# A change to a kernel

A Trainium2 kernel in raw Bass. Each change is traced through the code before it is run; then its result is given, and at the end why.

## The inputs

From the reference program:

~~~python
kernel_name = 'mk_macaron_d1_jaxref_r8_f81ab6'
~~~

The reference program's inputs, by name, type and shape:

~~~text
L0_attn_x: float32 [2, 1024, 128]
L0_attn_ln_g: float32 [2, 128]
L0_attn_ln_b: float32 [2, 128]
L0_attn_W_in: float32 [2, 256, 128]
L0_attn_b_in: float32 [2, 256]
L0_attn_W_h: float32 [2, 128, 128]
L0_attn_b_h: float32 [2, 128]
L0_attn_W_out: float32 [2, 128, 128]
L0_attn_b_out: float32 [2, 128]
L0_ffn_gate_w: float32 [8, 128]
L0_ffn_expert_gate: float32 [8, 352, 128]
L0_ffn_expert_up: float32 [8, 352, 128]
L0_ffn_expert_down: float32 [8, 128, 352]
L0_ffn_shared_gate: float32 [352, 128]
L0_ffn_shared_up: float32 [352, 128]
L0_ffn_shared_down: float32 [128, 352]
~~~

## The kernel

This version passes the check below. Parts that the changes do not touch are left out, as marked.

~~~python
from contextlib import ExitStack
import concourse.bass as bass
from concourse import mybir
F32 = mybir.dt.float32
F16 = mybir.dt.float16
U32 = mybir.dt.uint32
ALU = mybir.AluOpType
ACT = mybir.ActivationFunctionType
AX = mybir.AxisListType
P = 128
STEPS = 64
SEQS = 2
TOK = STEPS * SEQS
LAYERS = 2
EXPERTS = 8
FFNS = 1 + EXPERTS
START = (13, 24)
HALVES = 2 * STEPS
LEAD_HI, LEAD_LO = 3, 1
JOB0 = -15
SILU, MULTIPLY, DOWN = 4, dict(a=5, b=6), dict(a=8, b=9)
WEIGH, ACCUMULATE = dict(a=10, b=11), dict(a=11, b=12)
BASE_P0, BASE_P1, BASE_P2, BASE_FB, BASE_FA = 0, 27, 50, 55, 90
EPS = 1e-5
GUARD = 1e-20
X_SCALE = 16.0
W_SCALE = 64.0
UNSCALE = 1.0 / (X_SCALE * W_SCALE)
IN1 = dict(
    dve=["stats_x", "moments_x", "y", "stats_y", "moments_y", "normed"],
    pool=["eps_x", "rstd_x", "biased", "eps_y", "rstd_y", "gate", "saved"],
    pe=["turned", "projected"],
    act=["affine", "gate_tanh"])
IN2 = dict(
    dve=["y", "stats_y", "moments_y", "normed"],
    pool=["biased", "eps_y", "rstd_y", "gate"],
    pe=["read_out", "turned", "projected"],
    act=["affine", "gate_tanh"])
JOIN = dict(dve=["y", "x"], pool=[], pe=["read_out"], act=[])
FFN_IN = dict(
# ... lines 41 to 47 left out
    def __init__(self, n):
        self.static = n
    def parity(self, d):
        return (self.static + d) % 2
    def tile(self, d):
        return self.static + d
    def active(self, d, tiles):
        return 0 <= self.static + d < tiles
    def count(self, per, d, c, layer=0):
        return max(per * (self.static + d) + c, 0)
class Stage:
    def __init__(self, steps, sems):
        self.steps, self.sem = steps, sems
    def past(self, win, eng, step, d):
        steps = self.steps[eng]
        return win.count(len(steps), d, steps.index(step) + 1)
def macaron(nc, x, ln_g, ln_b, w_in, b_in, b_vh, b_h_row, w_h, w_out, b_out, gate_w, expert_gate,
            expert_up, expert_down, shared_gate, shared_up, shared_down, out):
    T = x.shape[1]
    TILES = T // STEPS
    F = shared_down.shape[0]
    CHUNKS = -(-F // P)
    CH = [min(P, F - c * P) for c in range(CHUNKS)]
    JOBS = FFNS * CHUNKS
    FIRST, LAST = -2, TILES + 2
    with ExitStack() as ctx:
        def sb(name, shape, dt=F32):
            return ctx.enter_context(nc.sbuf_tensor(name, shape, dt))
        def sem(name):
            return ctx.enter_context(nc.semaphore(name))
# ... lines 78 to 81 left out
        wi = sb("wi", [P, LAYERS, 2 * P])
        wh = sb("wh", [P, LAYERS, P])
        wo = sb("wo", [P, LAYERS, P])
# ... lines 85 to 92 left out
        ones = sb("ones", [P, TOK])
# ... lines 94 to 107 left out
        y0b = [sb(f"y0b{q}", [TOK, P]) for q in range(2)]
        y1b = [sb(f"y1b{q}", [TOK, P]) for q in range(2)]
        y0 = sb("y0", [TOK, P])
        y1 = sb("y1", [TOK, P])
        y2 = sb("y2", [TOK, P])
        hist = [[sb(f"hist{l}{q}", [P, TOK, 5]) for q in range(2)] for l in range(LAYERS)]
        gates = [[sb(f"gates{l}{q}", [P, TOK, 5]) for q in range(2)] for l in range(LAYERS)]
        u_tanh = [sb(f"u_tanh{l}", [P, TOK]) for l in range(LAYERS)]
        xn = [sb(f"xn{l}", [TOK, P]) for l in range(LAYERS)]
        xaT = [sb(f"xaT{l}", [P, TOK]) for l in range(LAYERS)]
# ... lines 118 to 127 left out
        zb = [[ctx.enter_context(nc.psum_tensor(f"zb{l}{q}", [P, 512], F32)) for q in range(2)]
              for l in range(LAYERS)]
        gu = [ctx.enter_context(nc.psum_tensor(f"gu{q}", [P, 2, 2 * TOK], F32)) for q in range(2)]
        dn = [ctx.enter_context(nc.psum_tensor(f"dn{q}", [P, 512], F32)) for q in range(2)]
        w_loaded = sem("w_loaded")
        gw_loaded = sem("gw_loaded")
        G_PARTS = [(0, 1)] + [(e, min(e + 2, FFNS)) for e in range(1, FFNS, 2)]
        D_PARTS = [(0, 1)] + [(e, min(e + 4, FFNS)) for e in range(1, FFNS, 4)]
# ... lines 136 to 138 left out
        out_stored = sem("out_stored")
        consts_dve = sem("consts_dve")
        consts_pool = sem("consts_pool")
        POOL_CONSTS = 17
        hi_made = sem("hi_made")
        lo_made = sem("lo_made")
        z_ready = [sem(f"z_ready{l}") for l in range(LAYERS)]
        c_ready = [sem(f"c_ready{l}") for l in range(LAYERS)]
        h_ready = [sem(f"h_ready{l}") for l in range(LAYERS)]
        gu_ready = sem("gu_ready")
        silu_ready = sem("silu_ready")
        hid_ready = {h: sem(f"hid_ready_{h}") for h in "ab"}
        dn_ready = sem("dn_ready")
        weighted_ready = {h: sem(f"weighted_ready_{h}") for h in "ab"}
        acc_done = {h: sem(f"acc_done_{h}") for h in "ab"}
        def stage(name, steps):
            return Stage(steps, {e: sem(f"{name}_{e}") for e, s in steps.items() if s})
        in1, in2, join = stage("in1", IN1), stage("in2", IN2), stage("join", JOIN)
        ffn_in = {h: stage(f"ffn_in_{h}", FFN_IN) for h in "ab"}
        block = ctx.enter_context(nc.Block())
        def windows(run, first=FIRST):
            for n in range(first, LAST + 1):
                run(Window(n))
        def rnn_step(win, l, slot):
            d = -l if slot >= START[l] else -1 - l
            return (d, (slot - START[l]) % STEPS) if win.active(d, TILES) else None
        begin = [JOB0 + j * HALVES // JOBS for j in range(JOBS)]
        def jobs_at(win, k, lag):
            for w in range(2):
                if k - w * HALVES - lag in begin and halves(win, w):
                    yield begin.index(k - w * HALVES - lag), w, halves(win, w)
        def splits_at(win, k, lead):
            if win.static in (-2, -1):
                for e in range(FFNS):
                    if begin[max(e * CHUNKS - lead, 0)] == k + (win.static + 1) * HALVES:
                        yield e
        def wide(win, w, e):
            n = win.static + w
            return 0 <= n <= TILES or n == TILES + 1 and e < FFNS // 2 + 1
        def halves(win, w):
            return [(h, d) for h, d in (("a", w + 1), ("b", w - 3)) if win.active(d, TILES)]
        def span(on):
            return slice(0 if on[0][0] == "a" else TOK, 2 * TOK if on[-1][0] == "b" else TOK)
        def at_step(buf, t):
            return buf[:, SEQS * t:SEQS * (t + 1), :].rearrange("p s c -> p (s c)")
        cols = {"a": slice(0, TOK), "b": slice(TOK, 2 * TOK)}
        rows = [slice(e * F + c * P, e * F + c * P + CH[c]) for e in range(FFNS) for c in range(CHUNKS)]
        @block.sync
        def _(sp):
            def window(win):
                d = 2
                if win.active(d, TILES):
                    sp.wait_ge(acc_done["a"], win.count(FFNS, 0, 1))
                    sp.wait_ge(ffn_in["a"].sem["dve"], ffn_in["a"].past(win, "dve", "normed", d - 1))
                    for s in range(SEQS):
                        t = win.tile(d)
                        src = x[s, bass.ds(t * STEPS, STEPS), :]
                        sp.dma_start(x0[win.parity(d)][s:TOK:SEQS, :], src)\
                          .then_inc(x_loaded, 16)
                d = -3
                if win.active(d, TILES):
                    sp.wait_ge(acc_done["b"], win.count(FFNS, d, FFNS))
                    sp.wait_ge(out_stored, win.count(32, d, 0))
                    for s in range(SEQS):
                        t = win.tile(d)
                        dst = out[s, bass.ds(t * STEPS, STEPS), :]
                        sp.dma_start(dst, acc_b[win.parity(d)][s:TOK:SEQS, :])\
                          .then_inc(out_stored, 16)
# ... lines 207 to 209 left out
            def load_gate_up(n):
                a, b = G_PARTS[n]
                for g, shared, routed in ((0, shared_gate, expert_gate), (1, shared_up, expert_up)):
                    src = shared if n == 0 else routed[:, (a - 1) * F:(b - 1) * F]
                    sp.dma_start(w32[g][:, a * F:b * F], src).then_inc(g_loaded[n], 16)
# ... lines 215 to 246 left out
        def _(pool):
            pool.memset(ident[:], 0.0).then_inc(consts_pool, 1)
            pool.memset(minus_half[:], -0.5).then_inc(consts_pool, 1)
            pool.memset(euler[:], 2.718281828459045).then_inc(consts_pool, 1)
            pool.iota(experts[:], pattern=[[1, EXPERTS]], base=0, channel_multiplier=0,
                      allow_small_or_imprecise_dtypes=True).then_inc(consts_pool, 1)
            pool.wait_ge(consts_pool, 4)
            pool.affine_select(out=ident[:], in_=ident[:], compare_op=ALU.not_equal, fill=1.0,
                               base=0, pattern=[[-1, P]], channel_multiplier=1)\
                .then_inc(consts_pool, 1)
            for l in range(LAYERS):
                for q in range(2):
                    pool.memset(gates[l][q][:], 0.0).then_inc(consts_pool, 1)
            for q in range(2):
                pool.memset(hidden[q][:, cols["b"]], 0.0).then_inc(consts_pool, 1)
                pool.memset(xs[q][:, :, cols["b"]], 0.0).then_inc(consts_pool, 1)
            pool.wait_ge(consts_pool, 13)
            for l in range(LAYERS):
                for q in range(2):
                    pool.memset(gates[l][q][:, :, 1], 1.0).then_inc(consts_pool, 1)
            pool.wait_ge(consts_pool, POOL_CONSTS)
            def rstd(win, stg, name, d, moments, suffix=""):
                pool.wait_ge(stg.sem["dve"], stg.past(win, "dve", moments, d))
                pool.tensor_scalar(ve[name][:], mv[name][:, 1:2], EPS, None, ALU.add).then_inc(stg.sem["pool"], 1)
                pool.wait_ge(stg.sem["pool"], stg.past(win, "pool", "eps" + suffix, d))
                pool.tensor_tensor(rs[name][:], ve[name][:], minus_half[:], ALU.pow).then_inc(stg.sem["pool"], 1)
            def gate_less_one(win, stg, l, d):
                q = win.parity(d)
                pool.wait_ge(stg.sem["act"], stg.past(win, "act", "gate_tanh", d))
                pool.tensor_scalar(gates[l][q][:, :, 2], u_tanh[l][:], 0.5, -0.5, ALU.mult, ALU.add).then_inc(stg.sem["pool"], 1)
            def route(win, h, k, base, d, q):
                stg, r = ffn_in[h], rt[h]
                if k == base + 19:
                    pool.wait_ge(stg.sem["dve"], stg.past(win, "dve", "top_logit", d))
                    pool.tensor_scalar(r["shifted"][:], r["logits"][:], r["top"][:, 0:1], None,
                                       ALU.subtract).then_inc(stg.sem["pool"], 1)
                    pool.wait_ge(stg.sem["pool"], stg.past(win, "pool", "shifted", d))
                    pool.tensor_tensor(r["exps"][:], euler[:], r["shifted"][:], ALU.pow).then_inc(stg.sem["pool"], 1)
                if k == base + 27:
                    pool.wait_ge(stg.sem["dve"], stg.past(win, "dve", "inv_total", d))
                    pool.tensor_scalar(r["probs"][:], r["exps"][:], r["inv"][:], None, ALU.mult).then_inc(stg.sem["pool"], 1)
                if k == base + 29:
                    pool.wait_ge(stg.sem["dve"], stg.past(win, "dve", "top_probs", d))
                    pool.tensor_tensor(r["pair"][:], r["ptop"][:, 0:1], r["ptop"][:, 1:2], ALU.add).then_inc(stg.sem["pool"], 1)
                    pool.wait_ge(stg.sem["pool"], stg.past(win, "pool", "pair", d))
                    pool.tensor_scalar(r["guarded"][:], r["pair"][:], GUARD, None, ALU.add).then_inc(stg.sem["pool"], 1)
                if k == base + 33:
                    pool.wait_ge(stg.sem["dve"], stg.past(win, "dve", "inv_pair", d))
                    pool.tensor_scalar(r["weights"][:], r["ptop"][:, 0:2], r["ipair"][:], 0.5,
                                       ALU.mult, ALU.mult).then_inc(stg.sem["pool"], 1)
                    pool.tensor_copy(r["index_f"][:], r["index"][:, 0:2]).then_inc(stg.sem["pool"], 1)
                    pool.wait_ge(stg.sem["pool"], stg.past(win, "pool", "index_f", d))
                    for n, name in enumerate(("first", "second")):
                        pool.tensor_scalar(r[name][:], experts[:], r["index_f"][:, n:n + 1],
                                           r["weights"][:, n:n + 1], ALU.is_equal, ALU.mult).then_inc(stg.sem["pool"], 1)
                    pool.wait_ge(stg.sem["pool"], stg.past(win, "pool", "second", d))
                    pool.tensor_tensor(comb[h][q][:], r["first"][:], r["second"][:], ALU.add).then_inc(stg.sem["pool"], 1)
# ... lines 304 to 314 left out
            def in_1(win, k, d):
                if k == BASE_P0 and win.static == 0:
                    pool.wait_ge(w_loaded, 16 * 10)
                if k == BASE_P0 + 2:
                    rstd(win, in1, "x", d, "moments_x", "_x")
                if k == BASE_P0 + 8:
                    pool.wait_ge(in1.sem["dve"], in1.past(win, "dve", "y", d))
                    pool.tensor_tensor(y0b[win.parity(d)][:], y0[:], bo[:, 0, :], ALU.add).then_inc(in1.sem["pool"], 1)
                if k == BASE_P0 + 10:
                    rstd(win, in1, "y0", d, "moments_y", "_y")
                if k == BASE_P0 + 23:
                    gate_less_one(win, in1, 0, d)
                if k == BASE_P2 + 6:
                    pool.wait_ge(join.sem["dve"], join.past(win, "dve", "x", d - 2))
                    pool.tensor_copy(x1[win.parity(d)][:], acc_a[win.parity(d)][:]).then_inc(in1.sem["pool"], 1)
            def in_2(win, k, d):
                if k == BASE_P1 + 4:
                    pool.wait_ge(in2.sem["dve"], in2.past(win, "dve", "y", d))
                    pool.tensor_tensor(y1b[win.parity(d)][:], y1[:], bo[:, 1, :], ALU.add).then_inc(in2.sem["pool"], 1)
                if k == BASE_P1 + 6:
                    rstd(win, in2, "y1", d, "moments_y", "_y")
                if k == BASE_P1 + 20:
                    gate_less_one(win, in2, 1, d)
            def window(win):
                for k in range(HALVES):
                    for h in "ab":
                        for j, w, on in jobs_at(win, k, ACCUMULATE[h]):
                            for hh, d in on:
                                if hh == h and j % CHUNKS == CHUNKS - 1:
                                    accumulate(win, h, w, d, j // CHUNKS)
                    if win.active(0, TILES):
                        in_1(win, k, 0)
                    if win.active(-1, TILES):
                        in_2(win, k, -1)
                    for h, base, d in (("b", BASE_FB, -2), ("a", BASE_FA, 2)):
                        if win.active(d, TILES):
                            if k == base + 2:
                                rstd(win, ffn_in[h], "f" + h, d, "moments")
                            route(win, h, k, base, d, win.parity(1))
            windows(window)
        @block.scalar
        def _(act):
            def split_high(e):
                for n, (a, b) in enumerate(G_PARTS):
                    if e == a:
                        act.wait_ge(g_loaded[n], 32)
                for g in range(2):
                    act.activation(w_hi[g][:, e * F:(e + 1) * F], w32[g][:, e * F:(e + 1) * F],
                                   ACT.Copy, scale=W_SCALE).then_inc(hi_made, 1)
            def drive_in(win, stg, l, k, base, d):
                q = win.parity(d)
                if k == base:
                    act.wait_ge(stg.sem["pe"], stg.past(win, "pe", "turned", d))
                    act.activation(xaT[l][:], zb[l][q][:, 3 * TOK:4 * TOK], ACT.Identity,
                                       scale=lng[:, l:l + 1], bias=lnb[:, l:l + 1]).then_inc(stg.sem["act"], 1)
                if k == base + 5:
                    act.wait_ge(stg.sem["pe"], stg.past(win, "pe", "projected", d))
                    act.activation(u_tanh[l][:], zb[l][q][:, TOK:2 * TOK], ACT.Tanh, scale=0.5,
                                       bias=half_bu[:, l:l + 1]).then_inc(stg.sem["act"], 1)
            def ffn_input(win, h, k, base, d, bank):
                stg = ffn_in[h]
                if k == base + 12:
                    act.wait_ge(stg.sem["pe"], stg.past(win, "pe", "turned", d))
                    act.activation(xs[win.parity(1)][:, 0, cols[h]], bank[:, 3 * TOK:4 * TOK],
                                       ACT.Copy, scale=X_SCALE).then_inc(stg.sem["act"], 1)
                if k == base + 13:
                    act.activation(fT[h][:], bank[:, 3 * TOK:4 * TOK], ACT.Copy).then_inc(stg.sem["act"], 1)
                if k == base + 17:
                    act.wait_ge(stg.sem["pe"], stg.past(win, "pe", "logits", d))
                    act.activation(rt[h]["logits"][:], bank[:, 2 * TOK:2 * TOK + EXPERTS],
                                       ACT.Copy).then_inc(stg.sem["act"], 1)
            def weigh(win, h, w, d, e):
                act.wait_ge(dn_ready, win.count(FFNS, w + 1, e + 1))
                if e == 1:
                    act.wait_ge(ffn_in[h].sem["pool"], ffn_in[h].past(win, "pool", "mix", d))
                act.wait_ge(acc_done[h], win.count(FFNS, d, e))
                weight = 0.5 if e == 0 else comb[h][win.parity(w)][:, e - 1:e]
                act.activation(weighted[h][:], dn[win.parity(w + e)][:, cols[h]], ACT.Copy,
                               scale=weight).then_inc(weighted_ready[h], 1)
            def window(win):
                if win.static == 0:
                    act.wait_ge(consts_dve, 4)
                for k in range(HALVES):
                    l = k % 2
                    for e in splits_at(win, k, LEAD_HI):
                        split_high(e)
                    at = rnn_step(win, l, k // 2)
                    if at:
                        d, t = at
                        act.wait_ge(z_ready[l], win.count(STEPS, d, t + 1, l))
                        z = zb[l][win.parity(d)][:, SEQS * t:SEQS * (t + 1)]
                        pd, pt = (d, t - 1) if t else (d - 1, STEPS - 1)
                        act.activation(
                            hist[l][win.parity(pd)][:, SEQS * pt:SEQS * (pt + 1), 3:5],
                            z.unsqueeze(2).to_broadcast([P, SEQS, 2]), ACT.Tanh, scale=-1.0)\
                           .then_inc(c_ready[l], 1)
                    for h in "ab":
                        for j, w, on in jobs_at(win, k, WEIGH[h]):
                            for hh, d in on:
                                if hh == h and j % CHUNKS == CHUNKS - 1:
                                    weigh(win, h, w, d, j // CHUNKS)
                    for j, w, on in jobs_at(win, k, SILU):
                        n, c = CH[j % CHUNKS], span(on)
                        act.wait_ge(gu_ready, win.count(JOBS, w + 1, j + 1))
                        act.activation(silu[win.parity(w + j)][0:n, c], gu[win.parity(w + j)][0:n, 0, c], ACT.Silu,
                                       scale=UNSCALE).then_inc(silu_ready, 1)
                    if win.active(0, TILES):
                        drive_in(win, in1, 0, k, BASE_P0 + 16, 0)
                    if win.active(-1, TILES):
                        drive_in(win, in2, 1, k, BASE_P1 + 13, -1)
                    if win.active(-2, TILES):
                        ffn_input(win, "b", k, BASE_FB, -2, zb[1][win.parity(-2)])
                    if win.active(2, TILES):
                        ffn_input(win, "a", k, BASE_FA, 2, zb[0][win.parity(1)])
            windows(window)
        @block.vector
        def _(dve):
            for l in range(LAYERS):
                dve.memset(at_step(hist[l][1], STEPS - 1), 0.0)
            dve.memset(bv_row[:], 0.0).then_inc(consts_dve, 1)
            dve.memset(ones[:], 1.0).then_inc(consts_dve, 1)
            def biases():
                dve.wait_ge(w_loaded, 16 * 10)
                dve.tensor_scalar(half_bu[:], bu[:], 0.5, None, ALU.mult).then_inc(consts_dve, 1)
                dve.tensor_tensor(bv_row[0:1, :, :], bv_row[0:1, :, :], bh_row[:], ALU.add)\
                   .then_inc(consts_dve, 1)
            def normalise(dst, src, name):
                return dve.tensor_scalar(dst[:], src[:], mv[name][:, 0:1], rs[name][:, 0:1],
                                         ALU.subtract, ALU.mult)
            def in_1(win, k, d):
                if k == BASE_P0:
                    dve.wait_ge(acc_done["a"], win.count(FFNS, d, FFNS))
                    dve.bn_stats(st["x"][:], acc_a[win.parity(d)][:]).then_inc(in1.sem["dve"], 1)
                if k == BASE_P0 + 1:
                    dve.wait_ge(in1.sem["dve"], in1.past(win, "dve", "stats_x", d))
                    dve.bn_aggr(mv["x"][:], st["x"][:]).then_inc(in1.sem["dve"], 1)
                if k == BASE_P0 + 7:
                    dve.wait_ge(in1.sem["pool"], in1.past(win, "pool", "rstd_x", d))
                    normalise(y0, acc_a[win.parity(d)], "x").then_inc(in1.sem["dve"], 1)
                if k == BASE_P0 + 8:
                    dve.wait_ge(in1.sem["dve"], in1.past(win, "dve", "y", d))
                    dve.bn_stats(st["y0"][:], y0[:]).then_inc(in1.sem["dve"], 1)
                if k == BASE_P0 + 9:
                    dve.wait_ge(in1.sem["dve"], in1.past(win, "dve", "stats_y", d))
                    dve.bn_aggr(mv["y0"][:], st["y0"][:]).then_inc(in1.sem["dve"], 1)
                if k == BASE_P0 + 13:
                    dve.wait_ge(in1.sem["pool"], in1.past(win, "pool", "rstd_y", d))
                    normalise(xn[0], y0, "y0").then_inc(in1.sem["dve"], 1)
            def in_2(win, k, d):
                if k == BASE_P1 + 3:
                    dve.wait_ge(in2.sem["pe"], in2.past(win, "pe", "read_out", d))
                    dve.wait_ge(in1.sem["pool"], in1.past(win, "pool", "biased", d))
                    dve.tensor_tensor(y1[:], zb[1][win.parity(d)][:, 2 * TOK:3 * TOK],
                                      y0b[win.parity(d)][:], ALU.add).then_inc(in2.sem["dve"], 1)
                if k == BASE_P1 + 4:
                    dve.wait_ge(in2.sem["dve"], in2.past(win, "dve", "y", d))
                    dve.bn_stats(st["y1"][:], y1[:]).then_inc(in2.sem["dve"], 1)
                if k == BASE_P1 + 5:
                    dve.wait_ge(in2.sem["dve"], in2.past(win, "dve", "stats_y", d))
                    dve.bn_aggr(mv["y1"][:], st["y1"][:]).then_inc(in2.sem["dve"], 1)
                if k == BASE_P1 + 10:
                    dve.wait_ge(in2.sem["pool"], in2.past(win, "pool", "rstd_y", d))
                    normalise(xn[1], y1, "y1").then_inc(in2.sem["dve"], 1)
            def join_x(win, k, d):
                if k == BASE_P2 + 2:
                    dve.wait_ge(join.sem["pe"], join.past(win, "pe", "read_out", d))
                    dve.wait_ge(in2.sem["pool"], in2.past(win, "pool", "biased", d))
                    dve.tensor_tensor(y2[:], zb[1][win.parity(d)][:, 2 * TOK:3 * TOK],
                                      y1b[win.parity(d)][:], ALU.add).then_inc(join.sem["dve"], 1)
                if k == BASE_P2 + 3:
                    dve.wait_ge(join.sem["dve"], join.past(win, "dve", "y", d))
                    dve.wait_ge(in1.sem["pool"], in1.past(win, "pool", "saved", d))
                    dve.tensor_tensor(x2[win.parity(d)][:], y2[:], x1[win.parity(d)][:], ALU.add).then_inc(join.sem["dve"], 1)
            def ffn_input(win, h, k, base, d):
                stg, r, name = ffn_in[h], rt[h], "f" + h
# ... lines 490 to 525 left out
            def split_low(e):
                for g in range(2):
                    dve.wait_ge(hi_made, 2 * e + g + 1)
                    part = slice(e * F, (e + 1) * F)
                    dve.scalar_tensor_tensor(out=w_lo[g][:, part], in0=w32[g][:, part],
                                             scalar=W_SCALE, in1=w_hi[g][:, part], op0=ALU.mult,
                                             op1=ALU.subtract).then_inc(lo_made, 1)
            def multiply(win, h, w, j):
                n, c = CH[j % CHUNKS], cols[h]
                if h == halves(win, w)[0][0]:
                    dve.wait_ge(silu_ready, win.count(JOBS, w + 1, j + 1))
                dve.scalar_tensor_tensor(out=hidden[win.parity(w + j)][0:n, c], in0=gu[win.parity(w + j)][0:n, 1, c],
                                         scalar=UNSCALE, in1=silu[win.parity(w + j)][0:n, c], op0=ALU.mult,
                                         op1=ALU.mult).then_inc(hid_ready[h], 1)
            def window(win):
                for k in range(HALVES):
                    l = k % 2
                    for e in splits_at(win, k, LEAD_LO):
                        split_low(e)
                    if win.static == -1 and k == HALVES - 20:
                        biases()
                    at = rnn_step(win, l, k // 2)
                    if at:
                        d, t = at
                        q = win.parity(d)
                        pd, pt = (d, t - 1) if t else (d - 1, STEPS - 1)
                        dve.wait_ge(c_ready[l], win.count(STEPS, d, t + 1, l))
                        if t == 0:
                            dve.wait_ge((in1, in2)[l].sem["pool"], (in1, in2)[l].past(win, "pool", "gate", d))
                        dve.tensor_tensor_scan(
                            out=at_step(hist[l][q], t)[:, 0:8],
                            data0=at_step(gates[l][q], t)[:, 0:8],
                            data1=at_step(hist[l][win.parity(pd)], pt)[:, 2:10],
                            initial=0.0, op0=ALU.mult, op1=ALU.subtract).then_inc(h_ready[l], 1)
                    for h in "ab":
                        for j, w, on in jobs_at(win, k, MULTIPLY[h]):
                            for hh, d in on:
                                if hh == h:
                                    multiply(win, h, w, j)
                    if win.active(0, TILES):
                        in_1(win, k, 0)
                    if win.active(-1, TILES):
                        in_2(win, k, -1)
                    if win.active(-2, TILES):
                        join_x(win, k, -2)
                        ffn_input(win, "b", k, BASE_FB, -2)
                    if win.active(2, TILES):
                        ffn_input(win, "a", k, BASE_FA, 2)
            windows(window)
        @block.tensor
        def _(pe):
            pe.wait_ge(consts_pool, 5)
            def project(win, stg, l, k, base, d):
# ... lines 579 to 591 left out
                if k == base + 5:
                    pe.matmul(bank[:, TOK:2 * TOK], wi[:, l, 0:P], xaT[l][:], start=False, stop=True,
                                  skip_group_check=True).then_inc(stg.sem["pe"], 1)
            def read_out(win, stg, l, k, base, d):
                if k == base:
                    q = win.parity(d)
                    if l == 0:
                        pe.wait_ge(ffn_in["b"].sem["act"], ffn_in["b"].past(win, "act", "logits_copied", d - 2))
                    pe.wait_ge(h_ready[l], win.count(STEPS, d, STEPS, l))
                    pe.matmul(zb[1][q][:, 2 * TOK:3 * TOK], hist[l][q][:, :, 2], wo[:, l, :], start=True, stop=True,
                                  skip_group_check=True).then_inc(stg.sem["pe"], 1)
            def ffn_input(win, h, k, base, d, bank):
                stg = ffn_in[h]
                if k == base + 10:
                    pe.wait_ge(stg.sem["dve"], stg.past(win, "dve", "normed", d))
                    pe.transpose(bank[:, 3 * TOK:4 * TOK], fn[h][:], ident[:]).then_inc(stg.sem["pe"], 1)
                if k == base + 15:
                    pe.wait_ge(stg.sem["act"], stg.past(win, "act", "full", d))
                    if win.static == FIRST:
                        pe.wait_ge(gw_loaded, 16)
                    pe.matmul(bank[:, 2 * TOK:2 * TOK + EXPERTS], fT[h][:], gw[:], start=True,
                                  stop=True, skip_group_check=True).then_inc(stg.sem["pe"], 1)
            def last_of(win, w, early):
                pairs = (("a", w + 1), ("b", w - 3))
                return [(h, d) for h, d in pairs
                        if win.active(d, TILES) or (early and win.static + d == TILES)]
            def gate_or_up(win, on, w, j, g, passes):
                e, ch = divmod(j, CHUNKS)
                n, q = CH[ch], win.parity(w + j)
                c = slice(0, 2 * TOK) if wide(win, w, e) else span(on)
                src = xs[win.parity(w)]
                if g == 0 and 0 in passes:
                    for h, d in last_of(win, w, j < 2):
                        pe.wait_ge(hid_ready[h], win.count(JOBS, d, j - 1))
                    if j == 0:
                        for h, d in on:
                            pe.wait_ge(ffn_in[h].sem["dve"], ffn_in[h].past(win, "dve", "low", d))
                if win.static + w == -1 and 0 in passes:
                    pe.wait_ge(lo_made, 2 * e + 2)
                dst = gu[q][0:n, g, c]
                r = rows[j]
                products = ((w_hi, 0), (w_hi, 1), (w_lo, 0), (w_lo, 1))
                last = 2
                passes = [p for p in passes if p <= last]
                for p in passes:
                    part, low = products[p]
                    mm = pe.matmul(dst, part[g][:, r], src[:, low, c], start=(g == 0 and p == 0),
                                   stop=(p == last), skip_group_check=True)
                if g == 1 and last in passes:
                    mm.then_inc(gu_ready, 1)
            def down(win, on, w, j, h):
# ... lines 643 to 659 left out
                if ch == CHUNKS - 1 and h == last:
                    mm.then_inc(dn_ready, 1)
            def window(win):
                for k in range(HALVES):
                    l = k % 2
                    if win.static == -1 and k == HALVES - 20:
                        pe.wait_ge(w_loaded, 16 * 10)
                        pe.wait_ge(consts_dve, 4)
                        pe.wait_ge(consts_pool, POOL_CONSTS)
                    at = rnn_step(win, l, k // 2)
                    if at:
                        d, t = at
                        pd, pt = (d, t - 1) if t else (d - 1, STEPS - 1)
                        if t == 0:
                            pe.wait_ge((in1, in2)[l].sem["act"], (in1, in2)[l].past(win, "act", "gate_tanh", d))
                        pe.wait_ge(h_ready[l], win.count(STEPS, d, t, l))
                        z = zb[l][win.parity(d)][:, SEQS * t:SEQS * (t + 1)]
                        pe.matmul(z, wh[:, l, :], hist[l][win.parity(pd)][:, SEQS * pt:SEQS * (pt + 1), 2], start=False,
                                  stop=True, skip_group_check=True).then_inc(z_ready[l], 1)
                    for lag, g, passes in ((0, 0, (0,)), (1, 0, (1, 2, 3)), (2, 1, (0, 1)), (3, 1, (2,))):
                        for j, w, on in jobs_at(win, k, lag):
                            gate_or_up(win, on, w, j, g, passes)
                    for h in "ab":
                        for j, w, on in jobs_at(win, k, DOWN[h]):
                            down(win, on, w, j, h)
                    if win.active(0, TILES):
                        project(win, in1, 0, k, BASE_P0 + 15, 0)
                    if win.active(-1, TILES):
                        read_out(win, in2, 0, k, BASE_P1, -1)
                        project(win, in2, 1, k, BASE_P1 + 12, -1)
                    if win.active(-2, TILES):
                        read_out(win, join, 1, k, BASE_P2, -2)
                        ffn_input(win, "b", k, BASE_FB, -2, zb[1][win.parity(-2)])
                    if win.active(2, TILES):
                        ffn_input(win, "a", k, BASE_FA, 2, zb[0][win.parity(1)])
            windows(window)
def kernel(**inputs):
# ... lines 697 to 701 left out
    D = b_in.shape[1] // 2
    def turned(w):
        return w.transpose(2, 0, 1).reshape(w.shape[2], -1)
# ... lines 705 to 718 left out
    for name, v in arrays.items():
        maps[name] = np.ascontiguousarray(v)
        args.append(nc.dram_tensor(name, v.shape, mybir.dt.from_np(v.dtype), kind="ExternalInput").ap())
    args.append(nc.dram_tensor("out", a["L0_attn_x"].shape, F32, kind="ExternalOutput").ap())
# ... lines 723 to 726 left out
~~~

## The check

Each version is built for the chip and then run in the instruction-level simulator with its race detector on. The run must end, and the outputs must be finite and agree with the reference within bounds. A version can fail by a data race, a semaphore race, a deadlock, NaN or inf, wrong values, a read of memory that it has not written, or a refusal by the build. The simulator fills memory that was never written with NaN and refuses most reads of bytes that still belong to an earlier tile.

## Change 1, to the kernel above

~~~diff
--- before.py
+++ after.py
@@ -14,25 +14,35 @@
 LAYERS = 2
 EXPERTS = 8
 FFNS = 1 + EXPERTS
-START = (13, 24)
+START = (15, 28)
 HALVES = 2 * STEPS
 LEAD_HI, LEAD_LO = 3, 1
 JOB0 = -15
 SILU, MULTIPLY, DOWN = 4, dict(a=5, b=6), dict(a=8, b=9)
 WEIGH, ACCUMULATE = dict(a=10, b=11), dict(a=11, b=12)
-BASE_P0, BASE_P1, BASE_P2, BASE_FB, BASE_FA = 0, 27, 50, 55, 90
+BASE_P0, BASE_P1, BASE_P2, BASE_FB, BASE_FA = 0, 31, 58, 63, 90
 EPS = 1e-5
 GUARD = 1e-20
 X_SCALE = 16.0
 W_SCALE = 64.0
 UNSCALE = 1.0 / (X_SCALE * W_SCALE)
+H_SCALE = 16384.0
+H_GRID = H_SCALE / 2048
+ROUND = 1.5 * 2 ** 23 * H_GRID
+SLOTS = 10
+HI, LO = 4, 8
+Z_SCALE = H_SCALE * W_SCALE
+GATE_FLOOR = -1.0 + 2.0 ** -24
+PIECES = 4
 IN1 = dict(
-    dve=["stats_x", "moments_x", "y", "stats_y", "moments_y", "normed"],
+    dve=["stats_x", "moments_x", "y", "stats_y", "moments_y", "normed", "gate", "gate_h",
+         "inverse0", "inverse1", "inverse2", "inverse3"],
     pool=["eps_x", "rstd_x", "biased", "eps_y", "rstd_y", "gate", "saved"],
     pe=["turned", "projected"],
     act=["affine", "gate_tanh"])
 IN2 = dict(
-    dve=["y", "stats_y", "moments_y", "normed"],
+    dve=["y", "stats_y", "moments_y", "normed", "gate", "gate_h",
+         "inverse0", "inverse1", "inverse2", "inverse3"],
     pool=["biased", "eps_y", "rstd_y", "gate"],
     pe=["read_out", "turned", "projected"],
     act=["affine", "gate_tanh"])
@@ -110,8 +120,12 @@
         y0 = sb("y0", [TOK, P])
         y1 = sb("y1", [TOK, P])
         y2 = sb("y2", [TOK, P])
-        hist = [[sb(f"hist{l}{q}", [P, TOK, 5]) for q in range(2)] for l in range(LAYERS)]
-        gates = [[sb(f"gates{l}{q}", [P, TOK, 5]) for q in range(2)] for l in range(LAYERS)]
+        hist = [[sb(f"hist{l}{q}", [P, TOK, SLOTS], F16) for q in range(2)] for l in range(LAYERS)]
+        coef = [[sb(f"coef{l}{q}", [P, TOK, SLOTS]) for q in range(2)] for l in range(LAYERS)]
+        feed = [[sb(f"feed{l}{q}", [P, SEQS, SLOTS]) for q in range(2)] for l in range(LAYERS)]
+        wh16 = [sb(f"wh16_{n}", [P, LAYERS, P], F16) for n in ("hi", "lo")]
+        wo16 = [sb(f"wo16_{n}", [P, LAYERS, P], F16) for n in ("hi", "lo")]
+        gate2 = [sb(f"gate2_{l}", [P, TOK]) for l in range(LAYERS)]
         u_tanh = [sb(f"u_tanh{l}", [P, TOK]) for l in range(LAYERS)]
         xn = [sb(f"xn{l}", [TOK, P]) for l in range(LAYERS)]
         xaT = [sb(f"xaT{l}", [P, TOK]) for l in range(LAYERS)]
@@ -139,12 +153,15 @@
         out_stored = sem("out_stored")
         consts_dve = sem("consts_dve")
         consts_pool = sem("consts_pool")
-        POOL_CONSTS = 17
+        rnn_hi = sem("rnn_hi")
+        POOL_CONSTS = 17 + 4 * 7
+        DVE_CONSTS = 7
         hi_made = sem("hi_made")
         lo_made = sem("lo_made")
         z_ready = [sem(f"z_ready{l}") for l in range(LAYERS)]
         c_ready = [sem(f"c_ready{l}") for l in range(LAYERS)]
         h_ready = [sem(f"h_ready{l}") for l in range(LAYERS)]
+        fed = [sem(f"fed{l}") for l in range(LAYERS)]
         gu_ready = sem("gu_ready")
         silu_ready = sem("silu_ready")
         hid_ready = {h: sem(f"hid_ready_{h}") for h in "ab"}
@@ -180,7 +197,11 @@
         def span(on):
             return slice(0 if on[0][0] == "a" else TOK, 2 * TOK if on[-1][0] == "b" else TOK)
         def at_step(buf, t):
-            return buf[:, SEQS * t:SEQS * (t + 1), :].rearrange("p s c -> p (s c)")
+            return buf[:, SEQS * t:SEQS * (t + 1), :].rearrange("p s c -> p (s c)")[:, 0:SEQS * SLOTS - 1]
+        def feed_slots(l, t):
+            return feed[l][t % 2][:].rearrange("p s (a b) -> p s a b", a=2)
+        def state(l, q, t, slot):
+            return hist[l][q][:, SEQS * t:SEQS * (t + 1), slot]
         cols = {"a": slice(0, TOK), "b": slice(TOK, 2 * TOK)}
         rows = [slice(e * F + c * P, e * F + c * P + CH[c]) for e in range(FFNS) for c in range(CHUNKS)]
         @block.sync
@@ -254,26 +275,32 @@
             pool.affine_select(out=ident[:], in_=ident[:], compare_op=ALU.not_equal, fill=1.0,
                                base=0, pattern=[[-1, P]], channel_multiplier=1)\
                 .then_inc(consts_pool, 1)
-            for l in range(LAYERS):
-                for q in range(2):
-                    pool.memset(gates[l][q][:], 0.0).then_inc(consts_pool, 1)
             for q in range(2):
                 pool.memset(hidden[q][:, cols["b"]], 0.0).then_inc(consts_pool, 1)
                 pool.memset(xs[q][:, :, cols["b"]], 0.0).then_inc(consts_pool, 1)
-            pool.wait_ge(consts_pool, 13)
+            pool.wait_ge(consts_pool, 9)
             for l in range(LAYERS):
                 for q in range(2):
-                    pool.memset(gates[l][q][:, :, 1], 1.0).then_inc(consts_pool, 1)
+                    pool.memset(coef[l][q][:], 0.0).then_inc(consts_pool, 1)
+                    pool.memset(feed[l][q][:], 0.0).then_inc(consts_pool, 1)
+            pool.wait_ge(consts_pool, 17)
+            for l in range(LAYERS):
+                for q in range(2):
+                    for slot, value in ((1, -1.0 / H_SCALE), (3, 1.0), (4, 1.0), (5, -1.0),
+                                        (7, -H_SCALE)):
+                        pool.memset(coef[l][q][:, :, slot], value).then_inc(consts_pool, 1)
+                    for slot, value in ((3, ROUND), (4, -ROUND)):
+                        pool.memset(feed[l][q][:, :, slot], value).then_inc(consts_pool, 1)
             pool.wait_ge(consts_pool, POOL_CONSTS)
             def rstd(win, stg, name, d, moments, suffix=""):
                 pool.wait_ge(stg.sem["dve"], stg.past(win, "dve", moments, d))
                 pool.tensor_scalar(ve[name][:], mv[name][:, 1:2], EPS, None, ALU.add).then_inc(stg.sem["pool"], 1)
                 pool.wait_ge(stg.sem["pool"], stg.past(win, "pool", "eps" + suffix, d))
                 pool.tensor_tensor(rs[name][:], ve[name][:], minus_half[:], ALU.pow).then_inc(stg.sem["pool"], 1)
-            def gate_less_one(win, stg, l, d):
+            def minus_gate(win, stg, l, d):
                 q = win.parity(d)
-                pool.wait_ge(stg.sem["act"], stg.past(win, "act", "gate_tanh", d))
-                pool.tensor_scalar(gates[l][q][:, :, 2], u_tanh[l][:], 0.5, -0.5, ALU.mult, ALU.add).then_inc(stg.sem["pool"], 1)
+                pool.wait_ge(stg.sem["dve"], stg.past(win, "dve", "gate", d))
+                pool.tensor_scalar(coef[l][q][:, :, 8], gate2[l][:], -0.5, None, ALU.mult).then_inc(stg.sem["pool"], 1)
             def route(win, h, k, base, d, q):
                 stg, r = ffn_in[h], rt[h]
                 if k == base + 19:
@@ -323,7 +350,7 @@
                 if k == BASE_P0 + 10:
                     rstd(win, in1, "y0", d, "moments_y", "_y")
                 if k == BASE_P0 + 23:
-                    gate_less_one(win, in1, 0, d)
+                    minus_gate(win, in1, 0, d)
                 if k == BASE_P2 + 6:
                     pool.wait_ge(join.sem["dve"], join.past(win, "dve", "x", d - 2))
                     pool.tensor_copy(x1[win.parity(d)][:], acc_a[win.parity(d)][:]).then_inc(in1.sem["pool"], 1)
@@ -334,7 +361,7 @@
                 if k == BASE_P1 + 6:
                     rstd(win, in2, "y1", d, "moments_y", "_y")
                 if k == BASE_P1 + 20:
-                    gate_less_one(win, in2, 1, d)
+                    minus_gate(win, in2, 1, d)
             def window(win):
                 for k in range(HALVES):
                     for h in "ab":
@@ -361,6 +388,10 @@
                 for g in range(2):
                     act.activation(w_hi[g][:, e * F:(e + 1) * F], w32[g][:, e * F:(e + 1) * F],
                                    ACT.Copy, scale=W_SCALE).then_inc(hi_made, 1)
+            def recurrent_high():
+                act.wait_ge(w_loaded, 16 * 10)
+                act.activation(wh16[0][:], wh[:], ACT.Copy, scale=W_SCALE).then_inc(rnn_hi, 1)
+                act.activation(wo16[0][:], wo[:], ACT.Copy, scale=W_SCALE).then_inc(rnn_hi, 1)
             def drive_in(win, stg, l, k, base, d):
                 q = win.parity(d)
                 if k == base:
@@ -393,21 +424,21 @@
                                scale=weight).then_inc(weighted_ready[h], 1)
             def window(win):
                 if win.static == 0:
-                    act.wait_ge(consts_dve, 4)
+                    act.wait_ge(consts_dve, DVE_CONSTS)
                 for k in range(HALVES):
                     l = k % 2
                     for e in splits_at(win, k, LEAD_HI):
                         split_high(e)
+                    if win.static == -1 and k == HALVES - 20:
+                        recurrent_high()
                     at = rnn_step(win, l, k // 2)
                     if at:
                         d, t = at
                         act.wait_ge(z_ready[l], win.count(STEPS, d, t + 1, l))
                         z = zb[l][win.parity(d)][:, SEQS * t:SEQS * (t + 1)]
-                        pd, pt = (d, t - 1) if t else (d - 1, STEPS - 1)
-                        act.activation(
-                            hist[l][win.parity(pd)][:, SEQS * pt:SEQS * (pt + 1), 3:5],
-                            z.unsqueeze(2).to_broadcast([P, SEQS, 2]), ACT.Tanh, scale=-1.0)\
-                           .then_inc(c_ready[l], 1)
+                        act.activation(feed_slots(l, t)[:, :, :, 1],
+                                       z.unsqueeze(2).to_broadcast([P, SEQS, 2]), ACT.Tanh,
+                                       scale=1.0 / Z_SCALE).then_inc(c_ready[l], 1)
                     for h in "ab":
                         for j, w, on in jobs_at(win, k, WEIGH[h]):
                             for hh, d in on:
@@ -430,17 +461,38 @@
         @block.vector
         def _(dve):
             for l in range(LAYERS):
-                dve.memset(at_step(hist[l][1], STEPS - 1), 0.0)
+                dve.memset(hist[l][1][:, SEQS * (STEPS - 1):SEQS * STEPS, :], 0.0)
             dve.memset(bv_row[:], 0.0).then_inc(consts_dve, 1)
-            dve.memset(ones[:], 1.0).then_inc(consts_dve, 1)
+            dve.memset(ones[:], Z_SCALE).then_inc(consts_dve, 1)
             def biases():
                 dve.wait_ge(w_loaded, 16 * 10)
                 dve.tensor_scalar(half_bu[:], bu[:], 0.5, None, ALU.mult).then_inc(consts_dve, 1)
                 dve.tensor_tensor(bv_row[0:1, :, :], bv_row[0:1, :, :], bh_row[:], ALU.add)\
                    .then_inc(consts_dve, 1)
+                dve.tensor_scalar(wi[:, :, P:2 * P], wi[:, :, P:2 * P], Z_SCALE, None, ALU.mult)\
+                   .then_inc(consts_dve, 1)
+                for n, (whole, half) in enumerate(((wh, wh16), (wo, wo16))):
+                    dve.wait_ge(rnn_hi, n + 1)
+                    dve.scalar_tensor_tensor(out=half[1][:], in0=whole[:], scalar=W_SCALE, in1=half[0][:],
+                                             op0=ALU.mult, op1=ALU.subtract).then_inc(consts_dve, 1)
             def normalise(dst, src, name):
                 return dve.tensor_scalar(dst[:], src[:], mv[name][:, 0:1], rs[name][:, 0:1],
                                          ALU.subtract, ALU.mult)
+            def gate(win, stg, l, k, base, d):
+                q = win.parity(d)
+                if k == base:
+                    dve.wait_ge(stg.sem["act"], stg.past(win, "act", "gate_tanh", d))
+                    dve.tensor_scalar(gate2[l][:], u_tanh[l][:], GATE_FLOOR, 1.0, ALU.max, ALU.add)\
+                       .then_inc(stg.sem["dve"], 1)
+                if k == base + 1:
+                    dve.wait_ge(stg.sem["dve"], stg.past(win, "dve", "gate", d))
+                    dve.tensor_scalar(coef[l][q][:, :, 2], gate2[l][:], H_SCALE / 2, None, ALU.mult)\
+                       .then_inc(stg.sem["dve"], 1)
+                for n in range(PIECES):
+                    if k == base + 2 + 2 * n:
+                        part = slice(n * TOK // PIECES, (n + 1) * TOK // PIECES)
+                        dve.wait_ge(stg.sem["dve"], stg.past(win, "dve", "gate_h", d))
+                        dve.reciprocal(coef[l][q][:, part, 6], coef[l][q][:, part, 2]).then_inc(stg.sem["dve"], 1)
             def in_1(win, k, d):
                 if k == BASE_P0:
                     dve.wait_ge(acc_done["a"], win.count(FFNS, d, FFNS))
@@ -460,12 +512,14 @@
                 if k == BASE_P0 + 13:
                     dve.wait_ge(in1.sem["pool"], in1.past(win, "pool", "rstd_y", d))
                     normalise(xn[0], y0, "y0").then_inc(in1.sem["dve"], 1)
+                gate(win, in1, 0, k, BASE_P0 + 22, d)
             def in_2(win, k, d):
                 if k == BASE_P1 + 3:
                     dve.wait_ge(in2.sem["pe"], in2.past(win, "pe", "read_out", d))
                     dve.wait_ge(in1.sem["pool"], in1.past(win, "pool", "biased", d))
-                    dve.tensor_tensor(y1[:], zb[1][win.parity(d)][:, 2 * TOK:3 * TOK],
-                                      y0b[win.parity(d)][:], ALU.add).then_inc(in2.sem["dve"], 1)
+                    dve.scalar_tensor_tensor(out=y1[:], in0=zb[1][win.parity(d)][:, 2 * TOK:3 * TOK],
+                                             scalar=1.0 / Z_SCALE, in1=y0b[win.parity(d)][:],
+                                             op0=ALU.mult, op1=ALU.add).then_inc(in2.sem["dve"], 1)
                 if k == BASE_P1 + 4:
                     dve.wait_ge(in2.sem["dve"], in2.past(win, "dve", "y", d))
                     dve.bn_stats(st["y1"][:], y1[:]).then_inc(in2.sem["dve"], 1)
@@ -475,12 +529,14 @@
                 if k == BASE_P1 + 10:
                     dve.wait_ge(in2.sem["pool"], in2.past(win, "pool", "rstd_y", d))
                     normalise(xn[1], y1, "y1").then_inc(in2.sem["dve"], 1)
+                gate(win, in2, 1, k, BASE_P1 + 19, d)
             def join_x(win, k, d):
                 if k == BASE_P2 + 2:
                     dve.wait_ge(join.sem["pe"], join.past(win, "pe", "read_out", d))
                     dve.wait_ge(in2.sem["pool"], in2.past(win, "pool", "biased", d))
-                    dve.tensor_tensor(y2[:], zb[1][win.parity(d)][:, 2 * TOK:3 * TOK],
-                                      y1b[win.parity(d)][:], ALU.add).then_inc(join.sem["dve"], 1)
+                    dve.scalar_tensor_tensor(out=y2[:], in0=zb[1][win.parity(d)][:, 2 * TOK:3 * TOK],
+                                             scalar=1.0 / Z_SCALE, in1=y1b[win.parity(d)][:],
+                                             op0=ALU.mult, op1=ALU.add).then_inc(join.sem["dve"], 1)
                 if k == BASE_P2 + 3:
                     dve.wait_ge(join.sem["dve"], join.past(win, "dve", "y", d))
                     dve.wait_ge(in1.sem["pool"], in1.past(win, "pool", "saved", d))
@@ -548,20 +604,31 @@
                     if at:
                         d, t = at
                         q = win.parity(d)
-                        pd, pt = (d, t - 1) if t else (d - 1, STEPS - 1)
-                        dve.wait_ge(c_ready[l], win.count(STEPS, d, t + 1, l))
                         if t == 0:
                             dve.wait_ge((in1, in2)[l].sem["pool"], (in1, in2)[l].past(win, "pool", "gate", d))
+                        if t % (STEPS // PIECES) == 0:
+                            piece = f"inverse{t // (STEPS // PIECES)}"
+                            dve.wait_ge((in1, in2)[l].sem["dve"], (in1, in2)[l].past(win, "dve", piece, d))
+                        if t or d + win.static:
+                            dve.wait_ge(fed[l], win.count(STEPS, d, t, l))
+                        dve.wait_ge(c_ready[l], win.count(STEPS, d, t + 1, l))
                         dve.tensor_tensor_scan(
-                            out=at_step(hist[l][q], t)[:, 0:8],
-                            data0=at_step(gates[l][q], t)[:, 0:8],
-                            data1=at_step(hist[l][win.parity(pd)], pt)[:, 2:10],
-                            initial=0.0, op0=ALU.mult, op1=ALU.subtract).then_inc(h_ready[l], 1)
+                            out=at_step(hist[l][q], t), data0=at_step(coef[l][q], t),
+                            data1=feed[l][t % 2][:].rearrange("p s c -> p (s c)")[:, 0:SEQS * SLOTS - 1],
+                            initial=0.0, op0=ALU.mult, op1=ALU.add).then_inc(h_ready[l], 1)
                     for h in "ab":
                         for j, w, on in jobs_at(win, k, MULTIPLY[h]):
                             for hh, d in on:
                                 if hh == h:
                                     multiply(win, h, w, j)
+                    if at:
+                        d, t = at
+                        dve.wait_ge(h_ready[l], win.count(STEPS, d, t + 1, l))
+                        dve.tensor_tensor(
+                            feed_slots(l, t + 1)[:, :, :, 0:3:2],
+                            state(l, q, t, HI).unsqueeze(2).unsqueeze(3).to_broadcast([P, SEQS, 2, 2]),
+                            state(l, q, t, LO).unsqueeze(2).unsqueeze(3).to_broadcast([P, SEQS, 2, 2]),
+                            ALU.add).then_inc(fed[l], 1)
                     if win.active(0, TILES):
                         in_1(win, k, 0)
                     if win.active(-1, TILES):
@@ -598,8 +665,10 @@
                     if l == 0:
                         pe.wait_ge(ffn_in["b"].sem["act"], ffn_in["b"].past(win, "act", "logits_copied", d - 2))
                     pe.wait_ge(h_ready[l], win.count(STEPS, d, STEPS, l))
-                    pe.matmul(zb[1][q][:, 2 * TOK:3 * TOK], hist[l][q][:, :, 2], wo[:, l, :], start=True, stop=True,
-                                  skip_group_check=True).then_inc(stg.sem["pe"], 1)
+                    for n, (slot, w) in enumerate(((HI, 0), (HI, 1), (LO, 0))):
+                        mm = pe.matmul(zb[1][q][:, 2 * TOK:3 * TOK], hist[l][q][:, :, slot], wo16[w][:, l, :],
+                                       start=(n == 0), stop=(n == 2), skip_group_check=True)
+                    mm.then_inc(stg.sem["pe"], 1)
             def ffn_input(win, h, k, base, d, bank):
                 stg = ffn_in[h]
                 if k == base + 10:
@@ -664,7 +733,7 @@
                     l = k % 2
                     if win.static == -1 and k == HALVES - 20:
                         pe.wait_ge(w_loaded, 16 * 10)
-                        pe.wait_ge(consts_dve, 4)
+                        pe.wait_ge(consts_dve, DVE_CONSTS)
                         pe.wait_ge(consts_pool, POOL_CONSTS)
                     at = rnn_step(win, l, k // 2)
                     if at:
@@ -674,8 +743,10 @@
                             pe.wait_ge((in1, in2)[l].sem["act"], (in1, in2)[l].past(win, "act", "gate_tanh", d))
                         pe.wait_ge(h_ready[l], win.count(STEPS, d, t, l))
                         z = zb[l][win.parity(d)][:, SEQS * t:SEQS * (t + 1)]
-                        pe.matmul(z, wh[:, l, :], hist[l][win.parity(pd)][:, SEQS * pt:SEQS * (pt + 1), 2], start=False,
-                                  stop=True, skip_group_check=True).then_inc(z_ready[l], 1)
+                        for n, (slot, w) in enumerate(((HI, 0), (HI, 1), (LO, 0))):
+                            mm = pe.matmul(z, wh16[w][:, l, :], state(l, win.parity(pd), pt, slot), start=False,
+                                           stop=(n == 2), skip_group_check=True)
+                        mm.then_inc(z_ready[l], 1)
                     for lag, g, passes in ((0, 0, (0,)), (1, 0, (1, 2, 3)), (2, 1, (0, 1)), (3, 1, (2,))):
                         for j, w, on in jobs_at(win, k, lag):
                             gate_or_up(win, on, w, j, g, passes)
~~~

### Trace

1. The diff in order.
   - Constants: START (15, 28), BASE_P1/P2/FB 31/58/63, scales and slots. IN1/IN2 gain six dve steps.
   - Buffers: fp16 `hist` with 10 slots; fp32 `coef`, `feed`, `gate2`; fp16 `wh16`, `wo16`.
   - Semaphores: `rnn_hi`, `fed`; POOL_CONSTS 45, DVE_CONSTS 7.
   - Views: `at_step` (19 elements), `feed_slots`, `state`.
   - Pool: memsets of `coef` and `feed`; `minus_gate` writes coef slot 8.
   - ACT: `recurrent_high`; tanh goes to `feed`.
   - DVE: wider memset, `ones` = Z_SCALE, scaled `wi`, low halves, `gate`, rescaled y1/y2, the scan, the `fed` add.
   - PE: three fp16 products for the recurrence and the read-out.

2. Do the constant counts add up? Pool: 4 + 1 = 5; four memsets of hidden/xs give 9; eight of coef/feed give 17; 4 × (5 + 2) = 28 give 45. DVE: bv_row, ones, half_bu, bias add, wi, wh low, wo low = 7. Both totals match their waits.

3. Can `biases` deadlock at window -1, k = 108? DVE waits `rnn_hi` 1 and 2. ACT issues both at k = 108, ahead of that k's jobs, after waiting only for `w_loaded`. ACT's earlier printed SILU and logits waits are for PE work of smaller k. PE blocks at k = 108 on `consts_dve` 7, after issuing that work. No cycle appears.

4. Who fills the fp16 weights before PE reads them? ACT writes the high half, DVE waits `rnn_hi`, then writes the low half with an increment of `consts_dve`. PE waits for 7. ACT's `wo` activation has `rnn_hi` 2, which DVE observed. The in-place `wi` scaling is also under the 7. Closed by `DVE_CONSTS`.

5. The scan by hand, H = 16384, old state h, gate g, candidate c. `feed_slots` splits 10 into 2 × 5, so ACT's index 1 is slots 1 and 6; `0:3:2` is slots 0, 2, 5, 7.
   - slot 0: 0·s + Hh = Hh; slot 1: -h + c.
   - slot 2: Hg(c-h) + Hh = Hh'; slot 3: + ROUND; slot 4: - ROUND = hi, on a grid of 8.
   - slot 5: Hh - hi; slot 6: that/(Hg) + c; slot 7: -(Hh-hi)/g - Hc + Hh.
   - slot 8: -g·slot 7 = Hh - hi + Hg(c-h) = lo; slot 9: 0.
   Sequence two starts with coef 0, so nothing leaks. The old recurrence gave h + g(c-h) with g = (1 + tanh)/2, the same update.

6. Are the numbers precise enough? ROUND = 1.5·2^26 has fp32 spacing 8, and |hi| ≤ 16384 is at most 2048 grid units, exact in fp16. |lo| is about 4 or less, so its fp16 error is about 1e-3, near 6e-8 after division by H. The gate floor gives gate2 ≥ 2^-24, coef slot 2 ≥ 2^-11 and reciprocal ≤ 2048, so no division by zero. The dropped low-low product is small.

7. Do scales agree at every consumer? Recurrent z is 64·16384 times the true value; input weights and the `ones` bias factor carry Z_SCALE; ACT applies 1/Z_SCALE. The u half of `wi` and `half_bu` stay unscaled. y1 and y2 divide by Z_SCALE. The full use of `ones` in `project` is partly left out; the known bias scaling agrees.

8. Does an inf appear in fp16 `hist`? Slot 3 holds about 1.0e8, above the fp16 maximum 65504; slots 6 and 7 may also exceed it for small g. The Trainium skill's VectorE page says compute is fp32 internally, so conversion at the output need not enter the carried state; slot 4 then comes back as finite hi. Readers of `hist` are PE (`HI`, `LO`) and the DVE add (`HI`, `LO`). Slots 3, 6 and 7 have no reader. Outputs stay finite. Whether the simulator objects to an intermediate inf written to an unread slot is not settled by the lines; this remains the main risk.

9. First step, layer 0: window 0, k = 30, t = 0. PE reads `hist[0][1]` step 63, zeroed by the DVE memset over both sequences and all 10 slots. `feed[0][0]` slots 0, 2, 5, 7 are zero from Pool. `fed` is skipped since t = 0 and tile = 0. Layer 1 starts in window 1, k = 57, parity 1 again. Is Pool's fill ordered before DVE and ACT? PE waited for 45, and projected/z_ready carry it through gate_tanh and c_ready. Closed.

10. Middle step t = 31: scan reads `feed[1]`, waits fed ≥ 31 and c_ready ≥ 32. The add waits h_ready ≥ 32 and writes `feed[0]`, whose reader scan 30 is complete. ACT's write of t = 32 into `feed[0]` follows z_ready 33, which follows h_ready 32. It may overlap the add, but on slots 1/6 against 0/2/5/7, separate fp32 words. At t = 63 the add writes `feed[0]`, next read by t = 0 of the next tile after fed ≥ 64.

11. Coefficient timing: in1 gate at k = 22, gate_h 23, pieces at 24, 26, 28, 30; step 0 at k = 30 needs inverse0. Step 16 needs inverse1, and so on. in2: gate 50, pieces 52, 54, 56, 58; step 0 at 57. List order equals issue order in both. Pool's slot 8 is awaited at t = 0. `gate2` reuse against Pool's read is closed by that same wait; `u_tanh` reuse by the scan that follows gate and reaches ACT through h_ready and z_ready. `coef` alternates by tile parity, with earlier scans ahead of the rewrite.

12. PSUM: layer 0's last step is at k = 28, read-out at 31; layer 1's last at 55, join at 58. Only the first read-out product starts, clearing the bank's bits after its z steps; the three products then accumulate. Steps of the next tile use the other bank. FB logits at 78 follow join's DVE read at 60.

13. Operands: ACT and DVE may read and write SBUF at these dtypes; the add has three free dimensions; both matmul inputs are fp16. Hist bytes fall from 10240 in each role to 10240 for hist plus 20480 for coef, with a few KiB more; the total cannot be formed.

14. Forecast: no race, count fault or wrong scale is found. The riskiest new access is the fp16 scan output with the rounding constant; the reads of only slots 4 and 8, with the fp32 carried state, close it for values. A pass is expected, with intermediate inf as the residual doubt.

Verdict before the run: it passes the check (chance of passing: 63 in 100).

### Result

The version passed the check. It also gave the right result on a Trainium2 chip.

## Why change 1 passed

A near version deadlocked:

~~~text
DeadlockException: Deadlock detected!
simulate(): machine quiescent with 53 timeline(s) still parked — deadlock:
  core 0 I-22371: parked on SemWait { wait: SyncWait { sync_type: semaphore, id: 121, ant_name: Some("h_ready0"), wait_mode: sem_ge_imm, wait_value: Some(3), wait_reg: None }, receive_overhead_ns: 29 }
  core 0 I-2239
~~~

From that version to this one:

~~~diff
--- before.py
+++ after.py
@@ -623,4 +623,5 @@
                                     multiply(win, h, w, j)
                     if at:
+                        d, t = at
                         dve.wait_ge(h_ready[l], win.count(STEPS, d, t + 1, l))
                         dve.tensor_tensor(
~~~

The easiest place to break is the new `fed` add after the multiply loop. `for hh, d in on:` reuses the name `d` that the step set from `at`. The second `d, t = at` restores it before `dve.wait_ge(h_ready[l], win.count(STEPS, d, t + 1, l))`.

Recount, window 0, layer 0: steps t = 0 and 1 fall at k = 30 and 32. For any `CHUNKS`, job j = 3·CHUNKS begins at -15 + 42 = 27, so `MULTIPLY["a"]` = 5 puts it at k = 32. There `halves(win, 0)` leaves d = 1, given at least two tiles. Without the line the wait becomes 64 + 2 = 66; with it, 2. Only DVE's own later scans raise `h_ready0`, so DVE would park for ever with the count at 2.

The near run fits: an instruction is parked on `h_ready0` with `wait_value: Some(3)`, likely PE's wait for t = 3. The message does not print DVE's own wait, so the 66 comes from the code. The sole differing line is the rebinding. The rule is Python name scope plus a monotone semaphore count, both read from the code.

The trace in hindsight. The forecast was right, but the deciding line went unexamined: step 10 takes "the add waits h_ready ≥ 32" as given and never tests whether `d` survives the multiply loop. Where a multiply job falls on the step's k, its value is right only through the second `d, t = at`.

Step 8 is false in "slots 6 and 7 may also exceed it": slot 6 is at most about 2 + 4·2048 = 8194, below 65504; only slot 7 (and slot 3) can pass it. Step 13 is false in "Hist bytes fall from 10240": four buffers take 10240 bytes per partition before and after. Step 12 is false for layer 0 in "clearing the bank's bits after its z steps": both read-outs write `zb[1][q]`, so the one at k = 31 clears that bank before layer 1's z steps of the same tile, which begin at k = 57. The phrase holds only for the join's read-out.

Step 7 leans on the partly left-out `project`. The result settles step 8's doubt: values past the fp16 maximum, written to slots that nothing reads, neither failed the check nor spoiled the chip result.

To carry over. When a change adds a wait after an inner loop in a step body, check that no loop variable between has rebound the names in its count, and evaluate the count at a trip where that loop runs.
